# A change to a kernel

A Trainium2 kernel in raw Bass. Each change is traced through the code before it is run; then its result is given, and at the end why.

## The inputs

From the reference program:

~~~python
kernel_name = 'mk_flamingo_gated_d1_seqx_r8_2be15c'
~~~

The reference program's inputs, by name, type and shape:

~~~text
x: float32 [8, 128, 128]
ctx_1024: float32 [8, 128, 128]
g_xattn: float32 [1]
g_ffn: float32 [1]
L0_xattn_Wq: float32 [128, 128]
L0_xattn_bq: float32 [128]
L0_xattn_Wkv: float32 [128, 256]
L0_xattn_bkv: float32 [256]
L0_xattn_Wout: float32 [128, 128]
L0_xattn_bout: float32 [128]
L0_ffn_Wg: float32 [8, 128]
L0_ffn_W1: float32 [8, 512, 128]
L0_ffn_b1: float32 [8, 512]
L0_ffn_Wo: float32 [128, 256]
L0_ffn_bo: float32 [128]
~~~

## The kernel

This version passes the check below. Parts that the changes do not touch are left out, as marked.

~~~python
import concourse.bass as bass
from concourse import mybir
from contextlib import ExitStack
def flamingo_gated_block(nc, x, ctx_in, g_xattn, g_ffn, Wq, bq, Wkv, bkv, Wout, bout, Wg, W1, b1, Wo, bo, out):
    fp32, fp32r, u32 = mybir.dt.float32, mybir.dt.float32r, mybir.dt.uint32
    ALU, ACT, AX = mybir.AluOpType, mybir.ActivationFunctionType, mybir.AxisListType
    T, P, D = x.shape
    NH = 16
    HD = D // NH
    NG = 4
    HG = NH // NG
    GP = P // NG
    SCALE = float(HD) ** -0.5
    NE, H2, _ = W1.shape
    NC = H2 // P
    HH = H2 // 2
    PH = HH // NC
    LN_EPS, TOP_EPS = 1e-5, 1e-9
    T0 = 2
    RB = 4
    PAIRS = NE // 2
    es = ExitStack()
    with es:
        def sb(name, shape, dt=fp32):
            return es.enter_context(nc.sbuf_tensor(name, shape, dt))
        def sem(name):
            return es.enter_context(nc.semaphore(name))
        xs = sb("xs", [P, T, D])
        cs = sb("cs", [P, T, D])
        wq = sb("wq", [D, D])
        wkv = sb("wkv", [D, 2 * D])
# ... lines 32 to 40 left out
        gates = sb("gates", [P, 2])
        ident = sb("ident", [P, P])
        head_mask = sb("head_mask", [P, HG])
        row_mask = sb("row_mask", [P, HG])
# ... lines 45 to 49 left out
        tanh_g = sb("tanh_g", [P, 2])
        wqk = sb("wqk", [D, 2, D])
        wv = sb("wv", [D, D])
        wout_t = sb("wout_t", [D, D])
        wo_t = sb("wo_t", [D, HH])
# ... lines 55 to 60 left out
        rstd = sb("rstd", [P, T])
        xn = sb("xn", [P, 3, D])
        xcT = sb("xcT", [D, 2, 2 * P])
        qk_hi = sb("qk_hi", [D, 3, 2, P], fp32r)
        qk_lo = sb("qk_lo", [D, 3, 2, P], fp32r)
        q_hi_m = sb("q_hi_m", [D, 3, HG, P], fp32r)
        q_lo_m = sb("q_lo_m", [D, 3, HG, P], fp32r)
# ... lines 68 to 103 left out
        w_copy = sb("w_copy", [P, D])
        w1b = sb("w1b", [P, NE, NC])
        w_hi = sb("w_hi", [D, NE, H2], fp32r)
        w_lo = sb("w_lo", [D, NE, H2], fp32r)
        sig = sb("sig", [P, 3, 2, HH])
        gl = sb("gl", [P, NE - 1, HH])
        gacc = sb("gacc", [P, 2, HH])
        gsum = sb("gsum", [P, 2, HH])
        gb = sb("gb", [P, HH])
        bo_share = sb("bo_share", [P, RB, D])
        gT = sb("gT", [P, 2, 2, P])
        y = sb("y", [P, 2, D])
        ps = es.enter_context(nc.psum_tensor("ps", [P, 8, 512], fp32))
        MXB, SCB, PVB, AB, WB, OB = 0, 2, 4, 5, 6, 7
        d_x = [sem(f"d_x{n}") for n in range(2)]
        d_c = [sem(f"d_c{n}") for n in range(2)]
        d_w1 = [sem(f"d_w1_{n}") for n in range(4)]
        d_out = [sem(f"d_out{n}") for n in range(2)]
        d_g, d_wq, d_wkv, d_bqk, d_bv, d_bout, d_wout, d_wo, d_wg, d_bo, d_b1 = [
            sem(n) for n in ("d_g", "d_wq", "d_wkv", "d_bqk", "d_bv", "d_bout", "d_wout", "d_wo", "d_wg", "d_bo",
                             "d_b1")]
        (s_setup, s_AT, s_AP, s_MX, s_mT, s_SC, s_PV, s_OT, s_aT, s_OP, s_XT, s_RT, s_WT, s_FF, s_GT, s_WO) = [
            sem(n) for n in ("s_setup", "s_AT", "s_AP", "s_MX", "s_mT", "s_SC", "s_PV", "s_OT", "s_aT", "s_OP",
                             "s_XT", "s_RT", "s_WT", "s_FF", "s_GT", "s_WO")]
        (a_tanh, a_setup, a_xc, a_hi, a_exp, a_o, a_aT, a_xT, a_lg, a_re, a_wh, a_sum, a_sig, a_gT) = [
            sem(n) for n in ("a_tanh", "a_setup", "a_xc", "a_hi", "a_exp", "a_o", "a_aT", "a_xT", "a_lg", "a_re",
                             "a_wh", "a_sum", "a_sig", "a_gT")]
        (v_chain, v_masks, v_idle, v_wqk, v_bout, v_var, v_xres, v_xn, v_bq, v_v, v_lo, v_max, v_mm, v_at, v_x1, v_var2, v_xn2,
         v_x2, v_route, v_comb, v_b1, v_wo, v_wl, v_woT, v_ones, v_g, v_gb, v_gs, v_y) = [
            sem(n) for n in ("v_chain", "v_masks", "v_idle", "v_wqk", "v_bout", "v_var", "v_xres", "v_xn", "v_bq", "v_v", "v_lo",
                             "v_max", "v_mm", "v_at", "v_x1", "v_var2", "v_xn2", "v_x2", "v_route", "v_comb",
                             "v_b1", "v_wo", "v_wl", "v_woT", "v_ones", "v_g", "v_gb", "v_gs", "v_y")]
        (p_zero, p_ident, p_const, p_iota, p_rstd, p_km, p_qh, p_ql, p_rstd2, p_wa, p_acc, p_res, p_x1) = [
            sem(n) for n in ("p_zero", "p_ident", "p_const", "p_iota", "p_rstd", "p_km", "p_qh", "p_ql", "p_rstd2", "p_wa",
                             "p_acc", "p_res", "p_x1")]
        block = es.enter_context(nc.Block())
        def bc(ap, n):
            return ap.unsqueeze(2).to_broadcast([ap.shape[0], ap.shape[1], n])
        def rep(ap, n):
            return ap.unsqueeze(1).to_broadcast([ap.shape[0], n, ap.shape[1]])
        def logits_bank(t):
            return OB if t < T - 2 else WB
        def on(t):
            return 0 <= t < T
        GROUPS = (0, T0, 2 * T0, T)
        BUSY = (9, 1, 3, 2, 0, 1, 3, 3, 3)
        LAST = T * PAIRS - 1
        LAST_ADDED = 3
        EARLY = 7
        ROUTE = {EARLY: (2,), EARLY + 1: (3,), EARLY + 2: (4, 5), EARLY + 3: (6,), EARLY + 4: (7,), EARLY + 5: (8,),
                 EARLY + 6: (9, 10), EARLY + 7: (11,)}
        ROUTE_STAGES = 12
        steps = range(-2, T + 2)
        @block.sync
        def _(sp):
            xt = x.rearrange("t p d -> p t d")
            w1t = W1.rearrange("e (p c) d -> p e (c d)", c=NC)
            sp.dma_start(xs[:, 0:T0], xt[:, 0:T0]).then_inc(d_x[0], 16)
            sp.dma_start(wq[:, :], Wq).then_inc(d_wq, 16)
            sp.dma_start(bvb[:, :], bkv.partition_broadcast(P)).then_inc(d_bv, 16)
            sp.dma_start(xs[:, T0:T], xt[:, T0:T]).then_inc(d_x[1], 16)
            sp.dma_start(w1[:, 0:2, :], w1t[:, 0:2, :]).then_inc(d_w1[0], 16)
            sp.dma_start(boutb[:, :], bout.partition_broadcast(P)).then_inc(d_bout, 16)
            sp.dma_start(cs[:, T0:T], ctx_in.rearrange("t p d -> p t d")[:, T0:T]).then_inc(d_c[1], 16)
            sp.dma_start(b1s[:, :, :], b1.rearrange("e (p c) -> p e c", c=NC)).then_inc(d_b1, 16)
            sp.dma_start(wout[:, :], Wout).then_inc(d_wout, 16)
            sp.dma_start(bob[:, :], bo.partition_broadcast(P)).then_inc(d_bo, 16)
            sp.dma_start(wo[:, :], Wo).then_inc(d_wo, 16)
            sp.dma_start(wg[:, :], Wg).then_inc(d_wg, 16)
            for n in range(1, 4):
                sp.dma_start(w1[:, 2 * n:2 * n + 2, :], w1t[:, 2 * n:2 * n + 2, :]).then_inc(d_w1[n], 16)
            for t in range(T):
                sp.wait_ge(v_y, t + 1)
                sp.dma_start(out[t], y[:, t % 2, :]).then_inc(d_out[t % 2], 16)
            for n in range(2):
                sp.wait_ge(d_out[n], 16 * (T // 2))
        @block.gpsimd
        def _(pool):
            nc.gpsimd.memset(ident[:, :], 0.0).then_inc(p_zero, 1)
            pool.dma_start(gates[:, 0:1], g_xattn.partition_broadcast(P)).then_inc(d_g, 16)
            pool.dma_start(gates[:, 1:2], g_ffn.partition_broadcast(P)).then_inc(d_g, 16)
            pool.wait_ge(p_zero, 1)
            nc.gpsimd.affine_select(out=ident[:, :], in_=ident[:, :], compare_op=ALU.not_equal, fill=1.0, base=0,
                                    pattern=[[-1, P]], channel_multiplier=1).then_inc(p_ident, 1)
            nc.gpsimd.memset(half_pow[:, :], -0.5).then_inc(p_const, 1)
            def inverse_deviation(n):
                g = slice(GROUPS[n], GROUPS[n + 1])
                pool.wait_ge(v_var, n + 1)
                nc.gpsimd.tensor_tensor(rstd[:, g], var_eps[:, g], half_pow[:, g], ALU.pow).then_inc(p_rstd, 1)
# ... lines 193 to 197 left out
            pool.wait_ge(p_const, 4)
            nc.gpsimd.memset(v_pad[:, :, :, HD:HD + 1], 1.0).then_inc(p_const, 1)
            for e in range(NE):
                nc.gpsimd.memset(iota8[:, e:e + 1], float(e)).then_inc(p_iota, 1)
            def biased_w1(e):
                pool.wait_ge(v_b1, e + 1)
                w = w1[:, e, :].rearrange("p (c d) -> p c d", c=NC)
                nc.gpsimd.tensor_tensor(w, w, bc(w1b[:, e, :], D), ALU.add).then_inc(p_wa, 1)
            def masked(t):
                hm = bc(head_mask[:, :], P)
                if t == 0:
                    pool.wait_ge(v_masks, 1)
                pool.wait_ge(a_hi, 2 * t + 1)
                if t >= 2:
                    pool.wait_ge(s_MX, NG * (t - 1))
                nc.gpsimd.tensor_tensor(k_hi_m[:, t % 2], rep(qk_hi[:, t % 3, 1, :].bitcast(fp32), HG), hm,
                                        ALU.mult).then_inc(p_km, 1)
                if t >= 3:
                    pool.wait_ge(s_SC, NG * (t - 2))
                pool.wait_ge(a_hi, 2 * t + 2)
                nc.gpsimd.tensor_tensor(q_hi_m[:, t % 3], rep(qk_hi[:, t % 3, 0, :].bitcast(fp32), HG), hm,
                                        ALU.mult).then_inc(p_qh, 1)
                pool.wait_ge(v_lo, 2 * t + 1)
                nc.gpsimd.tensor_tensor(q_lo_m[:, t % 3], rep(qk_lo[:, t % 3, 0, :].bitcast(fp32), HG), hm,
                                        ALU.mult).then_inc(p_ql, 1)
                if t == 0:
                    inverse_deviation(1)
            def expert_added(t, e):
                pool.wait_ge(v_g, NE * t + e + 1)
                if e > 1:
                    pool.wait_ge(p_acc, (NE - 3) * t + e - 1)
                nc.gpsimd.tensor_tensor(gacc[:, t % 2, :], gacc[:, t % 2, :], gl[:, e - 1, :],
                                        ALU.add).then_inc(p_acc, 1)
            def bias_residual(b):
                t = RB * b
                pool.wait_ge(v_route, ROUTE_STAGES * (b + 1))
                if b:
                    pool.wait_ge(p_res, 2 * b)
                nc.gpsimd.tensor_tensor(bo_share[:, :, :], rep(bob_t[:, :], RB), bc(scomb[:, t:t + RB], D),
                                        ALU.mult).then_inc(p_res, 1)
                pool.wait_ge(p_res, 2 * b + 1)
                nc.gpsimd.tensor_tensor(x1[:, t:t + RB, :], x1[:, t:t + RB, :], bo_share[:, :, :],
                                        ALU.add).then_inc(p_res, 1)
# ... lines 241 to 248 left out
                    inverse_deviation(2)
                if i == T:
                    bias_residual(0)
                if i == T:
                    for e in range(1, 4):
                        expert_added(0, e)
                if on(i - 1):
                    t = i - 1
                    pool.wait_ge(v_var2, t + 1)
                    nc.gpsimd.tensor_tensor(rstd2[:, t % 2:t % 2 + 1], var2[:, t % 2:t % 2 + 1],
                                            half_pow[:, 0:1], ALU.pow).then_inc(p_rstd2, 1)
            for t in range(T):
                if t == RB:
                    bias_residual(1)
                for e in range(4 if t == 0 else 1, NE - 2 if t < T - 1 else LAST_ADDED + 1):
                    expert_added(t, e)
        @block.scalar
        def _(act):
            ct = ctx_in.rearrange("t p d -> p t d")
            act.dma_start(cs[:, 0:T0], ct[:, 0:T0]).then_inc(d_c[0], 16)
            act.dma_start(wkv[:, :], Wkv).then_inc(d_wkv, 16)
            act.dma_start(bqk[:, 0:1], bq.unsqueeze(1)).then_inc(d_bqk, 16)
            act.dma_start(bqk[:, 1:3], bkv.rearrange("(d two) -> d two", two=2)).then_inc(d_bqk, 16)
            act.wait_ge(d_g, 32)
            nc.scalar.activation(tanh_g[:, :], gates[:, :], ACT.Tanh).then_inc(a_tanh, 1)
            def row_sum(e, c):
                if c == 0:
                    act.wait_ge(d_w1[e // 2], 16)
                if e >= 1 or c >= 1:
                    act.wait_ge(a_sum, NC * e + c)
                nc.scalar.activation(w_copy[:, :], w1[:, e, D * c:D * (c + 1)], ACT.Copy,
                                     accum_out=wsum[:, e, c:c + 1]).then_inc(a_sum, 1)
            def high_parts(t):
                act.wait_ge(s_AP, t + 1)
                if t == 0:
                    act.wait_ge(d_bqk, 32)
                    act.wait_ge(v_bq, 1)
                if t >= 3:
                    act.wait_ge(s_SC, NG * (t - 2))
                    act.wait_ge(p_ql, t - 2)
                    act.wait_ge(v_lo, 2 * (t - 2))
                for k in (1, 0):
                    nc.scalar.activation(qk_hi[:, t % 3, k, :], ps[:, AB, k * P:(k + 1) * P], ACT.Identity,
                                         bias=bqk[:, k:k + 1]).then_inc(a_hi, 1)
            def exp(t, g):
                act.wait_ge(s_SC, NG * t + g + 1)
                if t >= 2:
                    act.wait_ge(s_PV, NG * (t - 2) + g + 1)
                nc.scalar.activation(probs[:, t % 2, g, :], ps[:, SCB + g % 2, :], ACT.Exp).then_inc(a_exp, 1)
            def logits_out(t):
                act.wait_ge(s_RT, t + 1)
                nc.scalar.copy(lg[:, t, :], ps[:, logits_bank(t), 0:NE]).then_inc(a_lg, 1)
            def router_exp(b):
                act.wait_ge(v_route, ROUTE_STAGES * b + 2)
                nc.scalar.activation(pe8[:, :, :], lsub[:, :, :], ACT.Sigmoid if b else ACT.Exp).then_inc(a_re, 1)
            def sigmoid(n):
                if n >= 3:
                    act.wait_ge(v_g, 2 * (n - 2))
                for k, e in enumerate(((0, 2),) if n < LAST else ((0, 1), (1, 2))):
                    act.wait_ge(s_FF, n + 1 + k)
                    b = 2 * (n % 3)
                    nc.scalar.activation(
                        sig[:, n % 3, e[0]:e[1], :].rearrange("p e (c h) -> p e c h", c=NC),
                        ps[:, b + e[0]:b + e[1], :].rearrange("p e (c h) -> p e c h", c=NC)[:, :, :, PH:P],
                        ACT.Sigmoid).then_inc(a_sig, 1)
            def hidden_out(t):
                act.wait_ge(s_GT, t + 1)
                if t >= 2:
                    act.wait_ge(s_WO, t - 1)
                nc.scalar.copy(gT[:, t % 2, :, :], ps[:, 6, 0:2 * P]).then_inc(a_gT, 1)
            for i in steps:
                if on(i + 2):
                    t = i + 2
                    act.wait_ge(s_AT, t + 1)
                    if t >= 2:
                        act.wait_ge(s_AP, t - 1)
                    nc.scalar.copy(xcT[:, t % 2, :], ps[:, AB, 0:2 * P]).then_inc(a_xc, 1)
                if on(i - 1):
                    t = i - 1
                    act.wait_ge(s_PV, NG * (t + 1))
                    if t >= 2:
                        act.wait_ge(s_OT, t - 1)
                    nc.scalar.copy(o_sb[:, t % 2, :, :], ps[:, PVB, :]).then_inc(a_o, 1)
                if 3 <= i < T + 1:
                    logits_out(i - 3)
                if i == T:
                    sigmoid(0)
                if on(i):
                    exp(i, 0)
                    exp(i, 1)
                if i == -1:
                    for c in range(NC):
                        row_sum(0, c)
                if i > -2 and on(i + 2):
                    row_sum(i + 2, 0)
                if on(i + 2):
                    high_parts(i + 2)
                if i > -2 and on(i + 2):
                    row_sum(i + 2, 1)
                if on(i):
                    act.wait_ge(s_WT, i + 1)
                    nc.scalar.copy(w_hi[:, i, :], ps[:, WB, :]).then_inc(a_wh, 1)
                if i == T:
                    sigmoid(1)
                    sigmoid(2)
                if on(i - 1):
                    t = i - 1
                    act.wait_ge(s_aT, t + 1)
                    if t >= 2:
                        act.wait_ge(s_OP, t - 1)
                    nc.scalar.copy(attT[:, t % 2, :], ps[:, OB, 0:P]).then_inc(a_aT, 1)
                if on(i):
                    exp(i, 2)
                if i > -2 and on(i + 2):
                    row_sum(i + 2, 2)
                if i > -2 and on(i + 2):
                    row_sum(i + 2, 3)
                if on(i):
                    exp(i, 3)
                if i == T - 2:
                    router_exp(0)
                if i == T - 1:
                    nc.scalar.activation(table[:, :], tanh_g[:, 0:1], ACT.Sigmoid)
                if i == T:
                    sigmoid(3)
                    sigmoid(4)
                if on(i - 2):
                    t = i - 2
                    act.wait_ge(s_XT, t + 1)
                    if t >= 2:
                        act.wait_ge(s_RT, t - 1)
                        act.wait_ge(v_x2, t - 1)
                    nc.scalar.copy(xn2T[:, t % 2, :], ps[:, OB, 0:P]).then_inc(a_xT, 1)
                if i == T:
                    sigmoid(5)
                if i == T + 1:
                    logits_out(T - 2)
                    sigmoid(6)
                    logits_out(T - 1)
# ... lines 388 to 395 left out
        def _(dve):
            chain = [0]
            def link(ins):
                chain[0] += 1
                ins.then_inc(v_chain, 1)
                dve.wait_ge(v_chain, chain[0])
            def statistics(n):
                tiles = range(GROUPS[n], GROUPS[n + 1])
                dve.wait_ge(d_x[n > 0], 16)
                for t in tiles:
                    last = nc.vector.bn_stats(stats[:, t, :], xs[:, t, :])
                link(last)
                for t in tiles:
                    last = nc.vector.bn_aggr(mv[:, t, :], stats[:, t, :])
                link(last)
                nc.vector.tensor_scalar(var_eps[:, tiles[0]:tiles[-1] + 1], mv[:, tiles[0]:tiles[-1] + 1, 1],
                                        LN_EPS, None, ALU.add).then_inc(v_var, 1)
            nc.vector.memset(idle[:, :], 0.0).then_inc(v_idle, 1)
            statistics(0)
            dve.wait_ge(p_ident, 1)
            nc.vector.tensor_reduce(head_mask[:, :], ident[:, :].rearrange("p (g r d) -> p r g d", g=NG, r=HG),
                                    AX.XY, ALU.add)
            nc.vector.tensor_reduce(row_mask[:, :], ident[:, :].rearrange("p (g c) -> p c g", g=NG)[:, 0:HG, :],
                                    AX.X, ALU.add).then_inc(v_masks, 1)
            link(nc.vector.tensor_reduce(group_mask[:, :], ident[:, :].rearrange("p (g c) -> p g c", g=NG),
                                         AX.X, ALU.add))
            nc.vector.tensor_copy(ones_r[:, :, :], bc(group_mask[:, :], P)).then_inc(v_ones, 1)
            def bias_shares(e):
                dve.wait_ge(a_sum, NC * (e + 1))
                if e == 0:
                    dve.wait_ge(d_b1, 16)
                link(nc.vector.tensor_tensor(w1b[:, e, :], b1s[:, e, :], wsum[:, e, :], ALU.subtract))
                nc.vector.tensor_scalar(w1b[:, e, :], w1b[:, e, :], 1.0 / D, None, ALU.mult).then_inc(v_b1, 1)
            def normalized(t):
                if t in GROUPS:
                    dve.wait_ge(p_rstd, 1 + GROUPS.index(t))
                if t >= 3:
                    dve.wait_ge(s_AT, t - 2)
                nc.vector.tensor_scalar(xn[:, t % 3, :], xs[:, t, :], mv[:, t, 0:1], rstd[:, t:t + 1],
                                        ALU.subtract, ALU.mult).then_inc(v_xn, 1)
            def biased(t):
                dve.wait_ge(a_hi, 2 * (t + 1))
                if t == 0:
                    dve.wait_ge(d_bv, 16)
                    dve.wait_ge(p_const, 5)
                if t >= 3:
                    dve.wait_ge(s_PV, NG * (t - 2))
                nc.vector.tensor_tensor(v_pad[:, t % 3, :, 0:HD],
                                        ps[:, AB, 2 * P:3 * P].rearrange("p (h c) -> p h c", c=HD),
                                        bvb[:, :].rearrange("p (h c two) -> p h c two", c=HD, two=2)[:, :, :, 1],
                                        ALU.add).then_inc(v_v, 1)
                if t >= 3:
                    dve.wait_ge(s_SC, NG * (t - 2))
                    dve.wait_ge(p_ql, t - 2)
                for k in range(2):
                    nc.vector.scalar_tensor_tensor(qk_lo[:, t % 3, k, :], ps[:, AB, k * P:(k + 1) * P],
                                                   bqk[:, k:k + 1], qk_hi[:, t % 3, k, :].bitcast(fp32),
                                                   ALU.add, ALU.subtract).then_inc(v_lo, 1)
            def maxima(t, g):
                dve.wait_ge(s_MX, NG * t + g + 1)
                if g == 0 and t >= 2:
                    dve.wait_ge(s_mT, t - 1)
                if g == 0 and t == 0:
                    dve.wait_ge(p_const, 4)
                nc.vector.tensor_reduce(neg_max[:, t % 2, GP * g:GP * g + HG],
                                        ps[:, MXB + g % 2, :].rearrange("p (r j) -> p r j", r=HG),
                                        AX.X, ALU.max, negate=True).then_inc(v_max, 1)
            def route(b, stages):
                t0 = RB * b
                L = lg[:, t0:t0 + RB, :]
                for k in stages:
                    if k > 0:
                        dve.wait_ge(v_route, ROUTE_STAGES * b + k)
                    if k == 0:
                        dve.wait_ge(a_lg, t0 + RB)
                        last = nc.vector.tensor_reduce(lmax[:, :], L, AX.X, ALU.max)
                    elif k == 1:
                        last = nc.vector.tensor_tensor(lsub[:, :, :], L, bc(lmax[:, :], NE), ALU.subtract)
                    elif k == 2:
                        dve.wait_ge(a_re, b + 1)
                        if b:
                            link(nc.vector.tensor_scalar(lsub[:, :, :], pe8[:, :, :], -1.0, 1.0, ALU.mult, ALU.add))
                            link(nc.vector.reciprocal(lsub[:, :, :], lsub[:, :, :]))
                            link(nc.vector.tensor_tensor(pe8[:, :, :], pe8[:, :, :], lsub[:, :, :], ALU.mult))
                        last = nc.vector.tensor_reduce(psum8[:, :], pe8[:, :, :], AX.X, ALU.add)
                    elif k == 3:
                        last = nc.vector.reciprocal(prec8[:, :], psum8[:, :])
                    elif k == 4:
                        last = nc.vector.tensor_tensor(pr8[:, :, :], pe8[:, :, :], bc(prec8[:, :], NE), ALU.mult)
                    elif k == 5:
                        for n in range(RB):
                            last = nc.vector.max(top8[:, n, :], pr8[:, n, :])
                    elif k == 6:
                        for n in range(RB):
                            nc.vector.max_index(idx8[:, n, :], top8[:, n, :], pr8[:, n, :])
                        last = nc.vector.tensor_tensor(s2[:, :], top8[:, :, 0], top8[:, :, 1], ALU.add)
                    elif k == 7:
                        nc.vector.tensor_copy(idxf[:, :, :], idx8[:, :, 0:2])
# ... lines 494 to 503 left out
                    elif k == 10:
                        nc.vector.tensor_tensor(scomb[:, t0:t0 + RB], w2[:, :, 0], w2[:, :, 1], ALU.add)
                        for n in range(2):
                            last = nc.vector.tensor_tensor(eq8[:, n, :, :], eq8[:, n, :, :], bc(w2[:, :, n], NE),
                                                           ALU.mult)
                    else:
                        last = nc.vector.tensor_tensor(comb[:, t0:t0 + RB, :], eq8[:, 0, :, :], eq8[:, 1, :, :],
                                                       ALU.add)
                    last.then_inc(v_route, 1)
            def gated(n):
# ... lines 514 to 516 left out
                for e in (2 * (n % PAIRS), 2 * (n % PAIRS) + 1):
                    if n < LAST or e < NE - 1:
                        dve.wait_ge(a_sig, n + 1)
                    else:
                        dve.wait_ge(a_sig, n + 2)
                    if e == 0:
                        dst = gacc[:, t % 2, :]
                        if t >= 2:
                            dve.wait_ge(v_gs, t - 1)
                    else:
                        dst = gl[:, e - 1, :]
                        if t >= 1 and e < NE - 2:
                            dve.wait_ge(p_acc, (NE - 3) * (t - 1) + e)
                    h4 = ps[:, 2 * (n % 3) + e % 2, :].rearrange("p (c h) -> p c h", c=NC)
                    nc.vector.scalar_tensor_tensor(
                        dst.rearrange("p (c h) -> p c h", c=NC), h4[:, :, 0:PH], comb[:, t, e:e + 1],
                        sig[:, n % 3, e % 2, :].rearrange("p (c h) -> p c h", c=NC),
                        ALU.mult, ALU.mult).then_inc(v_g, 1)
                    if n == LAST and e == NE - 2:
                        dve.wait_ge(p_acc, (NE - 3) * t + LAST_ADDED)
                        dve.wait_ge(v_gb, T)
                        nc.vector.tensor_tensor(gb[:, :], gb[:, :], gacc[:, t % 2, :], ALU.add).then_inc(v_gb, 1)
                if n == LAST - 1 or (n < LAST and n % PAIRS == PAIRS - 1):
                    dve.wait_ge(v_g, 2 * (n + 1))
                    nc.vector.tensor_tensor(gb[:, :], gl[:, e - 2, :], gl[:, e - 1, :], ALU.add).then_inc(v_gb, 1)
            def experts_sum(t):
                if t >= 2:
                    dve.wait_ge(s_GT, t - 1)
                if t < T - 1:
                    dve.wait_ge(v_gb, t + 1)
                    dve.wait_ge(p_acc, (NE - 3) * (t + 1))
                    nc.vector.tensor_tensor(gsum[:, t % 2, :], gb[:, :], gacc[:, t % 2, :], ALU.add).then_inc(v_gs, 1)
                else:
                    dve.wait_ge(v_gb, T + 1)
                    link(nc.vector.tensor_tensor(gb[:, :], gb[:, :], gl[:, NE - 3, :], ALU.add))
                    dve.wait_ge(v_g, NE * T)
                    nc.vector.tensor_tensor(gsum[:, t % 2, :], gb[:, :], gl[:, NE - 2, :], ALU.add).then_inc(v_gs, 1)
            def result(t):
                if t % RB == 0:
                    dve.wait_ge(p_res, 2 * (t // RB + 1))
                dve.wait_ge(s_WO, t + 1)
                if t >= 2:
                    dve.wait_ge(d_out[t % 2], 16 * (t // 2))
                nc.vector.tensor_tensor(y[:, t % 2, :], ps[:, 7, 0:D], x1[:, t, :], ALU.add).then_inc(v_y, 1)
            normalized(0)
            normalized(1)
            dve.wait_ge(d_wq, 16)
            nc.vector.tensor_scalar(wqk[:, 0, :], wq[:, :], SCALE, None, ALU.mult)
            dve.wait_ge(d_wkv, 16)
            kv = wkv[:, :].rearrange("p (d two) -> p two d", two=2)
            nc.vector.tensor_copy(wqk[:, 1, :], kv[:, 0, :])
            nc.vector.tensor_copy(wv[:, :], kv[:, 1, :]).then_inc(v_wqk, 1)
            dve.wait_ge(d_bqk, 32)
            nc.vector.tensor_scalar(bqk[:, 0:1], bqk[:, 0:1], SCALE, None, ALU.mult).then_inc(v_bq, 1)
            dve.wait_ge(v_bq, 1)
            for i in steps:
# ... lines 573 to 581 left out
                if on(i - 1):
# ... lines 583 to 585 left out
                    if t >= 2:
                        dve.wait_ge(s_aT, t - 1)
                    link(nc.vector.reciprocal(rden[:, :], o[:, :, HD]))
                    nc.vector.tensor_tensor(att[:, t % 2, :].rearrange("p (h c) -> p h c", c=HD), o[:, :, 0:HD],
                                            bc(rden[:, :], HD), ALU.mult).then_inc(v_at, 1)
                if i == T - 2:
                    route(0, range(0, 2))
                if i == T - 1:
                    route(0, range(2, 8))
                if i == T:
                    gated(1)
                    gated(2)
                if on(i + 1) and i >= 0:
                    maxima(i + 1, 2)
                if on(i + 2) and i != -1:
                    biased(i + 2)
                if i == -1:
# ... lines 603 to 645 left out
                if i == -1:
# ... lines 647 to 651 left out
                    statistics(2)
                if on(i + 4) and i >= 0:
                    normalized(i + 4)
                if i == T:
# ... lines 656 to 658 left out
                    dve.wait_ge(p_rstd2, t + 1)
                    if t >= 2:
                        dve.wait_ge(s_XT, t - 1)
                    nc.vector.tensor_scalar(xn2[:, t % 2, :], x1[:, t, :], mv2[:, t % 2, 0:1],
                                            rstd2[:, t % 2:t % 2 + 1], ALU.subtract, ALU.mult).then_inc(v_xn2, 1)
                if on(i - 2):
                    t = i - 2
                    dve.wait_ge(a_xT, t + 1)
                    link(nc.vector.tensor_scalar(x_hi[:, t, :], xn2T[:, t % 2, :], 1.0, None, ALU.add))
                    nc.vector.scalar_tensor_tensor(x_lo[:, t, :], xn2T[:, t % 2, :], 1.0,
                                                   x_hi[:, t, :].bitcast(fp32), ALU.add,
                                                   ALU.subtract).then_inc(v_x2, 1)
                if i == T - 1:
                    gated(0)
                if i == T:
                    gated(4)
                    experts_sum(0)
                    gated(5)
                if i == T + 1:
                    gated(6)
                    route(1, range(0, 2))
            for n in range(EARLY, T * PAIRS):
                gated(n)
                if n in ROUTE:
                    route(1, ROUTE[n])
                if n % PAIRS == 0:
                    experts_sum(n // PAIRS - 1)
                if n == EARLY + 1:
                    result(0)
                elif n % PAIRS == PAIRS - 1 and EARLY < n < LAST:
                    result(n // PAIRS - 1)
            experts_sum(T - 1)
            result(T - 2)
            result(T - 1)
        @block.tensor
        def _(pe):
            mm = nc.tensor.matmul
            def project(t):
                pe.wait_ge(a_xc, t + 1)
                if t == 0:
                    pe.wait_ge(v_wqk, 1)
                xT, cT = xcT[:, t % 2, 0:P], xcT[:, t % 2, P:2 * P]
                mm(ps[:, AB, 0:P], wqk[:, 0, :], xT, start=True, stop=True)
                mm(ps[:, AB, P:2 * P], wqk[:, 1, :], cT, start=True, stop=True)
                mm(ps[:, AB, 2 * P:3 * P], cT, wv[:, :], start=True, stop=True).then_inc(s_AP, 1)
                if t < 2:
                    keep_busy(BUSY[2 + 2 * t])
            def max_scores(t, g):
                n = NG * t + g
                if g == 0:
                    pe.wait_ge(p_km, t + 1)
                    if t == 0:
                        pe.wait_ge(v_ones, 1)
                if n >= 2:
                    pe.wait_ge(v_max, n - 1)
                r = slice(GP * g, GP * (g + 1))
                mm(ps[:, MXB + g % 2, :], qk_hi[r, t % 3, 0, :], k_hi_m[r, t % 2, :, :], start=True,
                   stop=True).then_inc(s_MX, 1)
            def scores(t, g):
                n = NG * t + g
                if n >= 2:
                    pe.wait_ge(a_exp, n - 1)
                if g == 0:
                    pe.wait_ge(p_ql, t + 1)
                    pe.wait_ge(v_lo, 2 * (t + 1))
                r = slice(GP * g, GP * (g + 1))
                o = ps[:, SCB + g % 2, :]
                mm(o, qk_hi[r, t % 3, 1, :], q_hi_m[r, t % 3, :, :], start=True, stop=False)
                mm(o, qk_hi[r, t % 3, 1, :], q_lo_m[r, t % 3, :, :], start=False, stop=False)
                mm(o, qk_lo[r, t % 3, 1, :], q_hi_m[r, t % 3, :, :], start=False, stop=False)
                if g == 0:
                    pe.wait_ge(v_mm, t + 1)
                mm(o, ones_r[:, g, :], max_m[:, t % 2, :, :], start=False, stop=True).then_inc(s_SC, 1)
            def weighted(t, g):
                pe.wait_ge(a_exp, NG * t + g + 1)
                if g == 0 and t >= 1:
                    pe.wait_ge(a_o, t)
                for r in range(HG):
                    last = mm(ps[GP * r:GP * (r + 1), PVB, P * g:P * (g + 1)], v_pad[:, t % 3, HG * g + r, :],
                              probs[:, t % 2, g, P * r:P * (r + 1)], start=True, stop=True)
                last.then_inc(s_PV, 1)
            def logits(t):
                pe.wait_ge(a_xT, t + 1)
                if t >= 1:
                    pe.wait_ge(a_lg, t)
                mm(ps[:, logits_bank(t), 0:NE], xn2T[:, t % 2, :], wgT[:, :], start=True, stop=True).then_inc(s_RT, 1)
            def experts(n):
                t, j = n // PAIRS, n % PAIRS
                if j == 0:
                    pe.wait_ge(v_x2, t + 1)
                if n == 0:
                    pe.wait_ge(v_max, NG * T)
                if n == 1:
                    pe.wait_ge(a_exp, NG * T)
                if n == 2:
                    pe.wait_ge(a_o, T)
                if n >= 3:
                    pe.wait_ge(v_g, 2 * (n - 2))
                if t == 0:
                    pe.wait_ge(v_wl, 2 * j + 2)
                for e in (2 * j, 2 * j + 1):
                    o = ps[:, 2 * (n % 3) + e % 2, :]
                    mm(o, x_hi[:, t, :], w_hi[:, e, :], start=True, stop=False)
                    mm(o, x_hi[:, t, :], w_lo[:, e, :], start=False, stop=False)
                    last = mm(o, x_lo[:, t, :], w_hi[:, e, :], start=False, stop=True)
                    if n == LAST and e % 2 == 0:
                        last.then_inc(s_FF, 1)
                last.then_inc(s_FF, 1)
            def down(t):
                pe.wait_ge(a_gT, t + 1)
                if t >= 1:
                    pe.wait_ge(v_y, t)
                for k in range(2):
                    last = mm(ps[:, 7, 0:D], gT[:, t % 2, k, :], woT[:, k, :], start=(k == 0), stop=(k == 1))
                last.then_inc(s_WO, 1)
            def turn(t):
                pe.wait_ge(v_gs, t + 1)
                if t == 0:
                    pe.wait_ge(a_lg, T)
                else:
                    pe.wait_ge(a_gT, t)
                for k in range(2):
                    last = nc.tensor.transpose(ps[:, 6, P * k:P * (k + 1)], gsum[:, t % 2, P * k:P * (k + 1)],
                                               ident[:, :])
                last.then_inc(s_GT, 1)
            def keep_busy(n):
                for _ in range(n):
                    mm(ps[:, OB, :], idle[:, 0:P], idle[:, :], start=True, stop=True)
            pe.wait_ge(v_idle, 1)
            keep_busy(BUSY[0])
            pe.wait_ge(p_ident, 1)
            for i in steps:
                if on(i + 2):
                    t = i + 2
                    pe.wait_ge(v_xn, t + 1)
                    if t in (0, T0):
                        pe.wait_ge(d_c[t == T0], 16)
                    if t >= 1:
                        pe.wait_ge(v_lo, 2 * t)
                    nc.tensor.transpose(ps[:, AB, 0:P], xn[:, t % 3, :], ident[:, :])
                    nc.tensor.transpose(ps[:, AB, P:2 * P], cs[:, t, :], ident[:, :]).then_inc(s_AT, 1)
                    if t < 2:
                        keep_busy(BUSY[1 + 2 * t])
                if on(i - 1):
                    weighted(i - 1, 3)
                if 3 <= i < T + 1:
                    logits(i - 3)
                if i == T:
                    experts(1)
                if i == -1:
                    project(i + 2)
                if on(i):
                    scores(i, 0)
                if on(i + 1):
                    max_scores(i + 1, 0)
                    max_scores(i + 1, 1)
                if i == -1:
                    keep_busy(BUSY[5])
                if on(i - 1):
                    t = i - 1
                    pe.wait_ge(a_o, t + 1)
                    if t == 0:
                        pe.wait_ge(v_woT, 1)
                    if t >= 2:
                        pe.wait_ge(a_lg, t - 1)
                    for g in range(NG):
                        last = nc.tensor.transpose(ps[:, OB, P * g:P * (g + 1)], o_sb[:, t % 2, g, :], ident[:, :])
                    last.then_inc(s_OT, 1)
                if i == T:
                    experts(2)
                if on(i):
                    scores(i, 1)
                    weighted(i, 0)
                if on(i + 2) and i != -1:
                    project(i + 2)
                if on(i + 1):
                    max_scores(i + 1, 2)
                if on(i):
                    pe.wait_ge(p_wa, i + 1)
                    pe.wait_ge(v_mm, i + 1)
                    for c in range(NC):
                        last = nc.tensor.transpose(ps[:, WB, P * c:P * (c + 1)],
                                                   w1[:, i, D * c:D * (c + 1)], ident[:, :])
                    last.then_inc(s_WT, 1)
                if on(i - 1):
                    t = i - 1
                    pe.wait_ge(v_at, t + 1)
                    nc.tensor.transpose(ps[:, OB, 0:P], att[:, t % 2, :], ident[:, :]).then_inc(s_aT, 1)
                if i == T:
                    experts(3)
# ... lines 849 to 853 left out
                if i == -1:
                    keep_busy(BUSY[6])
                if on(i - 1):
                    t = i - 1
                    pe.wait_ge(a_aT, t + 1)
                    if t == 0:
                        pe.wait_ge(v_xres, 1)
                    mm(ps[:, OB, 0:D], attT[:, t % 2, :], wout_t[:, :], start=True, stop=True).then_inc(s_OP, 1)
                if i == -1:
                    keep_busy(BUSY[7])
                if on(i):
                    scores(i, 3)
# ... lines 866 to 868 left out
                if on(i - 2):
# ... lines 870 to 878 left out
                    pe.wait_ge(v_xn2, t + 1)
                    nc.tensor.transpose(ps[:, OB, 0:P], xn2[:, t % 2, :], ident[:, :]).then_inc(s_XT, 1)
                if on(i + 1):
                    t = i + 1
                    pe.wait_ge(v_max, NG * (t + 1))
                    if t >= 1:
                        pe.wait_ge(v_wl, t)
                    nc.tensor.transpose(ps[:, WB, 0:P], neg_max[:, t % 2, :], ident[:, :]).then_inc(s_mT, 1)
                if i == -1:
                    keep_busy(BUSY[8])
                if i == T:
                    experts(5)
# ... lines 891 to 894 left out
                if i == 0:
                    pe.wait_ge(v_wo, 1)
                    for k in range(2):
                        nc.tensor.transpose(ps[:, OB, k * D:(k + 1) * D], wo_t[:, k * P:(k + 1) * P], ident[:, :])
                    pe.wait_ge(d_wg, 16)
                    nc.tensor.transpose(ps[:, OB, 2 * P:2 * P + NE], wg[:, :], ident[0:NE, 0:NE]).then_inc(s_setup, 1)
            for n in range(EARLY, T * PAIRS):
                experts(n)
                if n == EARLY or n % PAIRS == 2:
                    turn(n // PAIRS - 1)
                if n == EARLY + 1 or (n % PAIRS == 3 and n > EARLY):
                    down(0 if n == EARLY + 1 else n // PAIRS - 1)
            turn(T - 1)
            down(T - 1)
_INS = ["x", "ctx_1024", "g_xattn", "g_ffn", "L0_xattn_Wq", "L0_xattn_bq", "L0_xattn_Wkv", "L0_xattn_bkv",
        "L0_xattn_Wout", "L0_xattn_bout", "L0_ffn_Wg", "L0_ffn_W1", "L0_ffn_b1", "L0_ffn_Wo", "L0_ffn_bo"]
def kernel(**inputs):
# ... lines 912 to 916 left out
    for name in _INS:
        a = np.ascontiguousarray(inputs[name])
        arrays[f"in_{name}"] = a
        args.append(nc.dram_tensor(f"in_{name}", a.shape, mybir.dt.from_np(a.dtype), kind="ExternalInput").ap())
    shape = inputs["x"].shape
    out = nc.dram_tensor("out", shape, mybir.dt.float32, kind="ExternalOutput").ap()
    flamingo_gated_block(nc, *args, out)
    r = run_bass_kernel_spmd(nc, [arrays], core_ids=[0])
    return r.results[0]["out"]
~~~

## The check

Each version is built for the chip and then run in the instruction-level simulator with its race detector on. The run must end, and the outputs must be finite and agree with the reference within bounds. A version can fail by a data race, a semaphore race, a deadlock, NaN or inf, wrong values, a read of memory that it has not written, or a refusal by the build. The simulator fills memory that was never written with NaN and refuses most reads of bytes that still belong to an earlier tile.

## Change 1, to the kernel above

~~~diff
--- before.py
+++ after.py
@@ -143,6 +143,8 @@
             return ap.unsqueeze(1).to_broadcast([ap.shape[0], n, ap.shape[1]])
         def logits_bank(t):
             return OB if t < T - 2 else WB
+        def proj_bank(t):
+            return SCB if t == 1 else AB
         def on(t):
             return 0 <= t < T
         GROUPS = (0, T0, 2 * T0, T)
@@ -288,7 +290,7 @@
                     act.wait_ge(p_ql, t - 2)
                     act.wait_ge(v_lo, 2 * (t - 2))
                 for k in (1, 0):
-                    nc.scalar.activation(qk_hi[:, t % 3, k, :], ps[:, AB, k * P:(k + 1) * P], ACT.Identity,
+                    nc.scalar.activation(qk_hi[:, t % 3, k, :], ps[:, proj_bank(t), k * P:(k + 1) * P], ACT.Identity,
                                          bias=bqk[:, k:k + 1]).then_inc(a_hi, 1)
             def exp(t, g):
                 act.wait_ge(s_SC, NG * t + g + 1)
@@ -317,12 +319,12 @@
                     act.wait_ge(s_WO, t - 1)
                 nc.scalar.copy(gT[:, t % 2, :, :], ps[:, 6, 0:2 * P]).then_inc(a_gT, 1)
             for i in steps:
-                if on(i + 2):
-                    t = i + 2
-                    act.wait_ge(s_AT, t + 1)
-                    if t >= 2:
-                        act.wait_ge(s_AP, t - 1)
-                    nc.scalar.copy(xcT[:, t % 2, :], ps[:, AB, 0:2 * P]).then_inc(a_xc, 1)
+                for t in ((0, 1) if i == -2 else () if i == -1 else (i + 2,)):
+                    if on(t):
+                        act.wait_ge(s_AT, t + 1)
+                        if t >= 2:
+                            act.wait_ge(s_AP, t - 1)
+                        nc.scalar.copy(xcT[:, t % 2, :], ps[:, proj_bank(t), 0:2 * P]).then_inc(a_xc, 1)
                 if on(i - 1):
                     t = i - 1
                     act.wait_ge(s_PV, NG * (t + 1))
@@ -336,13 +338,14 @@
                 if on(i):
                     exp(i, 0)
                     exp(i, 1)
-                if i == -1:
-                    for c in range(NC):
-                        row_sum(0, c)
-                if i > -2 and on(i + 2):
+                if i >= 0 and on(i + 2):
                     row_sum(i + 2, 0)
                 if on(i + 2):
                     high_parts(i + 2)
+                if i == -1:
+                    for c in range(NC):
+                        row_sum(0, c)
+                    row_sum(1, 0)
                 if i > -2 and on(i + 2):
                     row_sum(i + 2, 1)
                 if on(i):
@@ -441,14 +444,14 @@
                 if t >= 3:
                     dve.wait_ge(s_PV, NG * (t - 2))
                 nc.vector.tensor_tensor(v_pad[:, t % 3, :, 0:HD],
-                                        ps[:, AB, 2 * P:3 * P].rearrange("p (h c) -> p h c", c=HD),
+                                        ps[:, proj_bank(t), 2 * P:3 * P].rearrange("p (h c) -> p h c", c=HD),
                                         bvb[:, :].rearrange("p (h c two) -> p h c two", c=HD, two=2)[:, :, :, 1],
                                         ALU.add).then_inc(v_v, 1)
                 if t >= 3:
                     dve.wait_ge(s_SC, NG * (t - 2))
                     dve.wait_ge(p_ql, t - 2)
                 for k in range(2):
-                    nc.vector.scalar_tensor_tensor(qk_lo[:, t % 3, k, :], ps[:, AB, k * P:(k + 1) * P],
+                    nc.vector.scalar_tensor_tensor(qk_lo[:, t % 3, k, :], ps[:, proj_bank(t), k * P:(k + 1) * P],
                                                    bqk[:, k:k + 1], qk_hi[:, t % 3, k, :].bitcast(fp32),
                                                    ALU.add, ALU.subtract).then_inc(v_lo, 1)
             def maxima(t, g):
@@ -698,9 +701,9 @@
                 if t == 0:
                     pe.wait_ge(v_wqk, 1)
                 xT, cT = xcT[:, t % 2, 0:P], xcT[:, t % 2, P:2 * P]
-                mm(ps[:, AB, 0:P], wqk[:, 0, :], xT, start=True, stop=True)
-                mm(ps[:, AB, P:2 * P], wqk[:, 1, :], cT, start=True, stop=True)
-                mm(ps[:, AB, 2 * P:3 * P], cT, wv[:, :], start=True, stop=True).then_inc(s_AP, 1)
+                mm(ps[:, proj_bank(t), 0:P], wqk[:, 0, :], xT, start=True, stop=True)
+                mm(ps[:, proj_bank(t), P:2 * P], wqk[:, 1, :], cT, start=True, stop=True)
+                mm(ps[:, proj_bank(t), 2 * P:3 * P], cT, wv[:, :], start=True, stop=True).then_inc(s_AP, 1)
                 if t < 2:
                     keep_busy(BUSY[2 + 2 * t])
             def max_scores(t, g):
@@ -788,17 +791,18 @@
             keep_busy(BUSY[0])
             pe.wait_ge(p_ident, 1)
             for i in steps:
-                if on(i + 2):
-                    t = i + 2
-                    pe.wait_ge(v_xn, t + 1)
-                    if t in (0, T0):
-                        pe.wait_ge(d_c[t == T0], 16)
-                    if t >= 1:
-                        pe.wait_ge(v_lo, 2 * t)
-                    nc.tensor.transpose(ps[:, AB, 0:P], xn[:, t % 3, :], ident[:, :])
-                    nc.tensor.transpose(ps[:, AB, P:2 * P], cs[:, t, :], ident[:, :]).then_inc(s_AT, 1)
-                    if t < 2:
-                        keep_busy(BUSY[1 + 2 * t])
+                for t in ((0, 1) if i == -2 else () if i == -1 else (i + 2,)):
+                    if on(t):
+                        pe.wait_ge(v_xn, t + 1)
+                        if t in (0, T0):
+                            pe.wait_ge(d_c[t == T0], 16)
+                        if t >= 2:
+                            pe.wait_ge(v_lo, 2 * t)
+                        nc.tensor.transpose(ps[:, proj_bank(t), 0:P], xn[:, t % 3, :], ident[:, :])
+                        nc.tensor.transpose(ps[:, proj_bank(t), P:2 * P], cs[:, t, :],
+                                            ident[:, :]).then_inc(s_AT, 1)
+                if i < 0:
+                    keep_busy(BUSY[1 if i == -2 else 3])
                 if on(i - 1):
                     weighted(i - 1, 3)
                 if 3 <= i < T + 1:
~~~

### Trace

**Step 1. The hunks in order.**
1. `proj_bank(t)` is new: bank `SCB` = 2 for t = 1, else `AB` = 4.
2. `high_parts` reads `ps[:, proj_bank(t), ...]` into `qk_hi`, with `a_hi` unchanged.
3. ACT's `xcT` copy: i = -2 handles tiles 0 and 1, i = -1 none, later trips i + 2. It touches `s_AT`, `s_AP`, `a_xc`.
4. ACT order at i = -1: `row_sum(0, c)` and `row_sum(1, 0)` move behind `high_parts(1)`. They touch `a_sum`, `wsum`, `w_copy`.
5. `biased` reads `proj_bank(t)`, with `v_v` and `v_lo` unchanged.
6. `project` writes `proj_bank(t)`, with `s_AP` unchanged.
7. PE's input transposes: tiles 0 and 1 both at i = -2. The `v_lo` wait now starts at t = 2 instead of t = 1. The `keep_busy(BUSY[1])` and `keep_busy(BUSY[3])` calls move after the transposes.

**Step 2. Hunks 1 and 6: is bank 2 free for tile 1, and is tile 1 finished before the scores use it?**
The first other writer is `scores(0, 0)`, with `o = ps[:, SCB + g % 2, :]`, bank 2. Its n is 0, so there is no `a_exp` wait. Its own wait `v_lo >= 2` covers tile 0 only. Earlier in trip i = 0, PE runs the tile-2 transposes behind `pe.wait_ge(v_lo, 2 * t)` = 4. The value 4 is reached by the last instruction of `biased(1)`, which itself waited for `a_hi >= 4`. So both ACT reads and the DVE reads of bank 2 precede it. The line `if t >= 2: pe.wait_ge(v_lo, 2 * t)` closes this. Before tile 1, nothing writes bank 2, and `keep_busy` writes `OB` = 7.

**Step 3. Bank 4 with tile 0.**
`project(0)` overwrites the transposes after `a_xc >= 1`, which the copy of tile 0 gives. The next writer of bank 4 is the tile-2 transpose, behind `v_lo >= 4`. Tile 0's readers are earlier on the same queues. ACT's copy of tile 1 may run while PE writes bank 4, but it reads bank 2, so no bank is shared. The PSUM page's rule about two engines on one bank × quadrant is kept here.

**Step 4. Hunk 3: `xcT` and `xn`.**
`xcT[:, 0]` and `xcT[:, 1]` are distinct slots for tiles 0 and 1. Tile 2 reuses slot 0 behind `s_AP >= 1`. Tile 1 has its data: `v_xn >= 2` for `xn`, and `d_c[0]` was awaited at t = 0 for `cs[:, 0:T0]`. `project(1)` waits for `a_xc >= 2` before it overwrites bank 2. That closes.

**Step 5. Hunk 4: can the row-sum move make a cycle?**
`high_parts(1)` needs `s_AP >= 2`, which needs `a_xc >= 2` and `v_wqk`; none of them needs a row sum. `row_sum` counts stay in the order 0..3, then 4 for (1, 0), then (1, 1) with `a_sum >= 5`. The wait on `d_w1[0]` sits at c = 0 of each. No cycle is visible in the printed lines.

**Step 6. Hunk 7: what did the removed wait at t = 1 protect?**
In the earlier version, trip i = -1 on PE began with `pe.wait_ge(v_lo, 2)`. The increment comes from `biased(0)`, which starts with `dve.wait_ge(a_hi, 2 * (t + 1))` = 2. So PE knew that both halves of `qk_hi` for tile 0 were written. The bank reason for the wait is gone, but the trip also holds `max_scores(0, 0)`:

`mm(ps[:, MXB + g % 2, :], qk_hi[r, t % 3, 0, :], k_hi_m[r, t % 2, :, :], ...)`

It reads `qk_hi[:, 0, 0, :]`, the q half. `high_parts` writes `for k in (1, 0)`: k = 1 first, taking `a_hi` to 1, then the q half, taking it to 2. The question is which wait now puts the q write before this read.

- `max_scores` itself waits for `p_km >= 1` and `v_ones >= 1`.
- `p_km` comes from `masked(0)`, behind `pool.wait_ge(a_hi, 2 * t + 1)` = 1. That is the k half only; Pool waits for `a_hi >= 2` after that instruction.
- `v_ones` comes from DVE's mask setup, before any projection.
- `project(1)`, just before on PE, waits for `a_xc >= 2`. Earlier that copy stood at i = -1, behind `high_parts(0)` on ACT, so it too implied `a_hi` = 2. Hunk 3 moves it to i = -2, ahead of `high_parts(0)`. This second route is gone as well.
- The transposes of tile 1 now wait only for `v_xn >= 2`, and `project(0)` for `a_xc >= 1` and `v_wqk`.

For g = 0 and 1, n is 0 and 1, so `v_max` is not awaited either. Some Pool trip lines (241 to 248) are left out. On the printed ones, no edge carries `a_hi` = 2 to PE before `max_scores(0, 0)`.

**Step 7. Would the matmul be late enough anyway?**
Pool's `k_hi_m` product is 4 × 128 elements per partition, while the q activation is 128 elements, directly behind the k one on ACT. Values will probably be right. Yet ACT's write and PE's read are on different engines, and the Trainium skill's architecture page says that engines synchronise only through semaphores. Duration is not an edge, so a race detector has an unordered pair on `qk_hi` tile 0.

**Step 8. Is the same pair ordered for other tiles, so that it is not merely an artefact of the passing code?**
For t = 1 at i = 0, PE waits for `v_lo >= 4`, which implies `a_hi >= 4`. For a middle tile, t = 4 at i = 3, it waits for `v_lo >= 10`. For the last, t = T - 1 at i = T - 2, no input transpose runs. However, PE's `a_aT` wait in trip T - 3 follows an ACT copy that is queued behind `high_parts(T - 1)`. So those are ordered, and only tile 0 lost its edge.

**Step 9. Remaining readers for tile 0.**
`scores(0, 0)` waits for `p_ql >= 1` and `v_lo >= 2`, and sits behind `v_lo >= 4`, so its operands are ordered. `k_hi_m` is ordered by `p_km`. Hunks 2 and 5 follow the bank that `project` writes. No new operand breaks an engine rule: ACT and DVE read PSUM, and PE writes it.

**Step 10. Weighing.**
The bank move is covered by `v_lo >= 4`. The fault is the q half of `qk_hi` for tile 0: PE reads it in `max_scores(0, 0)` knowing only `a_hi >= 1`. Both former guarantees, the `v_lo >= 2` wait and the ACT order behind `a_xc >= 2`, are removed. The lack of order holds on every schedule, whatever the timing. The forecast is a data race in SBUF between ACT's write and PE's read.

Verdict before the run: it fails with a data race (chance of passing: 10 in 100).

### Result

The version failed with a data race.

~~~text
RaceCondition: Single-core race (core 0)
READ(qk_hi) without proper synchronization with prior op WRITE(qk_hi) which is Activation instruction #9, but this READ is only synchronized with Activation instructions through #8.
Prior Instruction I-340 : ACT Activation out=[dt.float32r@qk_hi_set:[[768, 128], [1, 128]]] in=[dt.float32@ps_set+2560:[[4096, 128], [1, 128]], dt.float32@bqk_set:[[3, 128], [1, 1]], 1, 0] func=ActivationFunctionType.Identity  update:S[a_hi]++1
Current Instruction I-1565 :  PE Matmult wait:S[v_ones]>=1 out=[dt.float32@ps_set:[[4096, 128], [1, 512]]] in=[dt.float32r@k_hi_m_set:[[1024, 32], [1, 512]], dt.float32r@qk_hi_set:[[768, 32], [1, 128]]] start_tensor_calc=True stop_tensor_calc=True tile_size=(32, 128) tile_position=(0, 0)  update:S[s_MX]++1
~~~

## Trying a fix

Step 6 found this. The READ is `max_scores(0, 0)`, I-1565, whose matmul carries the `v_ones` wait; the WRITE is I-340, the q half from `high_parts(0)`, Activation instruction #9. Knowledge through #8 is the k half, carried by `p_km`. A repair must bring `a_hi >= 2` to PE.

~~~diff
--- before.py
+++ after.py
@@ -712,4 +712,5 @@
                     pe.wait_ge(p_km, t + 1)
                     if t == 0:
+                        pe.wait_ge(a_hi, 2)
                         pe.wait_ge(v_ones, 1)
                 if n >= 2:
~~~

The wait counts both increments of `high_parts(0)`, so the q write precedes all `max_scores(0, g)` reads. ACT reaches it after `s_AP >= 1` and the tile-1 copy, and neither needs those reads, so no cycle arises. Later `a_hi` increments follow the counted ones on ACT. Tiles from 1 on keep their order. The remaining risk is a second race that this one hid, perhaps in left-out lines touched by the moved row sums. Chance of passing: 88 in 100.

The patched version passed the check.

The run confirms that the added wait clears the race and starts no deadlock, and shows no second fault; the patched version was not run on a chip. The patch cures the fault: `pe.wait_ge(a_hi, 2)` stands before the matmul that reads the q half. It gives up only the chance for PE to start that matmul before ACT has written that half, and no part of the change. No hunk was tested alone.

## Why change 1 failed

The rule is the one that step 7 takes from the Trainium skill's architecture page: engines run in parallel and synchronise only through semaphores. Before the change two routes protected the q read of tile 0: PE's `v_lo` wait ahead of tile 1's transposes, and the place of ACT's tile 1 copy behind `high_parts(0)`.

A chip has the same unordered read, which can take whatever the bytes of the q half held before ACT's write.

The trace in hindsight. Step 6 decided it: it named the read and both lost routes. Its left-out Pool lines are settled by the result: they supply no edge.

Steps 1 and 3 used a wrong bank. Step 1 says "else `AB` = 4" and step 3 is headed "Bank 4 with tile 0". The code assigns `AB` = 5 (`PVB` is 4), and the message's `ps_set+2560` agrees, since 2560 / 512 = 5. The ordering argument of step 3 holds for bank 5.

Step 7's "Values will probably be right" is a guess that no run shows. Step 5's search for a cycle agrees with the patched version, which ran to its end.

To carry over. When a wait is dropped because its bank hazard is gone, or a copy is moved ahead on its queue, list every later read or write that relied on the wait or on the copy's old place. Check each half of a two-part write against the count that the remaining waits imply.
